# A change to a kernel

A Trainium2 kernel in raw Bass. Each change is traced through the code before it is run; then its result is given, and at the end why.

## The inputs

From the reference program:

~~~python
kernel_name = 'mk_early_fusion_d1_tok_img4096_r4_01d379'
~~~

The reference program's inputs, by name, type and shape:

~~~text
x: float32 [4, 128, 64, 2]
txt: float32 [4, 512, 1024]
L0_tok_log_dt: float32 [128]
L0_tok_B: float32 [128, 64, 2]
L0_tok_inv_A_real: float32 [128, 64]
L0_tok_A_imag: float32 [128, 64]
L0_attn_W_in: float32 [4096, 1024]
L0_attn_conv_w: float32 [2048, 4]
L0_attn_conv_b: float32 [2048]
L0_attn_Wx: float32 [96, 2048]
L0_attn_dt_ln_w: float32 [64]
L0_attn_b_ln_w: float32 [16]
L0_attn_c_ln_w: float32 [16]
L0_attn_Wdt: float32 [2048, 64]
L0_attn_dt_bias: float32 [2048]
L0_attn_A: float32 [2048, 16]
L0_attn_D_param: float32 [2048]
L0_attn_W_out: float32 [1024, 2048]
L0_ffn_A_w: float32 [512, 1024]
L0_ffn_B_w: float32 [1024, 512]
L0_ffn_Wq_w: float32 [16, 1024]
L0_ffn_keys: float32 [64, 16]
~~~

## The kernel

This version passes the check below. Parts that the changes do not touch are left out, as marked.

~~~python
import numpy as np
from contextlib import ExitStack
import concourse.bass as bass
from concourse import mybir
P = 128
F32 = mybir.dt.float32
F32R = mybir.dt.float32r
ALU = mybir.AluOpType
ACT = mybir.ActivationFunctionType
AX = mybir.AxisListType.X
B = 4
HS, NS = 128, 64
L = 1024
KC = L // P
TOK = 640
TT = TOK // P
HALF = TOK // 2
D = 2048
DC = D // P
N = 16
R = 64
RBC = R + 2 * N
TAPS = 4
E = 64
RANK = 8
RD = 16
BN = E * RANK
MC = BN // P
NA, NB1, NB2 = 16, 8, 8
NV = NA + NB1 + NB2
TWO_PI_HI = 6.28125
TWO_PI_MID = 0.0019350051879882812
TWO_PI_LO = 2 * np.pi - TWO_PI_HI - TWO_PI_MID
ROUND = 1.5 * 2.0 ** 23
PI_MAX = 3.1415925
LN_EPS = 1e-5
RMS_EPS = 1e-6
def tokens_part(nc, a, sem):
    with ExitStack() as ctx:
        sb = lambda name, shape: ctx.enter_context(nc.sbuf_tensor(name, shape, F32))
# ... lines 41 to 56 left out
        ps = [ctx.enter_context(nc.psum_tensor(f"t_ps{g}", [P, 8, 64], F32)) for g in range(8)]
# ... lines 58 to 67 left out
        def _(sp):
            n = 0
            for half in range(2):
                rows = slice(64 * half, 64 * half + 64)
                for dst, src in ((aim, a["aimT"]), (iar, a["iarT"]), (br, a["brT"]), (bi, a["biT"])):
                    sp.dma_start(dst[rows, :], src).then_inc(ld, 16)
                sp.dma_start(cr[rows, :, :], a["crT"]).then_inc(ld, 16)
                sp.dma_start(ci[rows, :, :], a["ciT"]).then_inc(ld, 16)
                n += 6
            sp.dma_start(ldt[:, :], a["log_dt"].partition_broadcast(P)).then_inc(ld, 16)
            sp.dma_start(cst[:, :], a["cst"]).then_inc(ld, 16)
            assert n + 2 == 14
            sp.wait_ge(ev, 8)
            for hh in range(2):
                for c in range(B):
                    p0 = 64 * hh + NA * c
                    dst = a["h_all"][c, 64 * hh:64 * hh + 64, :].rearrange("h (a b) -> a h b", a=NA)
                    sp.dma_start(dst, kout[p0:p0 + NA, :, :]).then_inc(st, 16)
            for c in range(B):
                sp.dma_start(a["h_all"][c, P:TOK, :], a["txt"][c]).then_inc(st, 16)
            sp.wait_ge(st, 16 * 12)
# ... lines 89 to 92 left out
        def _(act):
            act.wait_ge(ld, 16 * 14)
            act.activation(small["dt"][:], ldt[:], ACT.Exp).then_inc(ac, 1)
            act.activation(small["are"][:], iar[:], ACT.Exp).then_inc(ac, 1)
            act.wait_ge(dv, marks_mag)
            act.activation(mag[:], mag[:], ACT.Exp).then_inc(ac, 1)
            for x, (t, m) in enumerate(((own, marks_arg[0]), (swp, marks_arg[1]))):
                act.wait_ge(dv, m)
                act.activation(t[:], t[:], ACT.Sin).then_inc(ac, 1)
# ... lines 102 to 187 left out
        def _(pe):
            pe.wait_ge(dv, marks["w"])
            for g in range(8):
                for x in range(8):
                    for hh in range(2):
                        h = 64 * hh + 8 * g + x
                        last = pe.matmul(ps[g][64 * hh:64 * hh + 64, x, :], w[:, h, :], e2[:, h, :],
                                         start=True, stop=True)
                last.then_inc(mm, 1)
CREDIT = 4
DMA = 16
RING_A, RING_U, RING_C = 4, 2, 3
SHARE = 4
def done(count):
    return count + CREDIT
def stored(count):
    return DMA * count + DMA
def over_chunks(eng, body):
    with eng.Fori(0, DC // 2 - 1) as c2:
        for place in range(2):
            body(2 * c2 + place, place, c2, False)
    for place in range(2):
        body(DC - 2 + place, place, DC // 2 - 1, place == 1)
def newton_step(dve, v, r, t, eps, counter, at):
    dve.scalar_tensor_tensor(out=t, in0=v, scalar=eps, in1=r, op0=ALU.add, op1=ALU.mult).then_inc(counter, 1)
    dve.wait_ge(counter, done(at + 1))
    dve.tensor_tensor(t, t, r, ALU.mult).then_inc(counter, 1)
    dve.wait_ge(counter, done(at + 2))
    dve.tensor_scalar(t, t, -0.5, 1.5, ALU.mult, ALU.add).then_inc(counter, 1)
    dve.wait_ge(counter, done(at + 3))
    dve.tensor_tensor(r, r, t, ALU.mult).then_inc(counter, 1)
    dve.wait_ge(counter, done(at + 4))
def row(t, i):
    return t[bass.ds(i, 1)].squeeze(0)
def mixer_part(nc, a, sem):
    with ExitStack() as ctx:
        sb = lambda name, shape: ctx.enter_context(nc.sbuf_tensor(name, shape, F32))
        pair = lambda name: [sem(f"{name}{x}") for x in range(2)]
        b_bc, c_bc = sb("b_bc", [P, N, TOK]), sb("c_bc", [P, N, TOK])
        xnT = sb("xnT", [P, 2, KC, TOK])
        decay = sb("decay", [P, RING_A, TOK])
# ... lines 229 to 245 left out
        conv_b, dt_bias, d_par = (vec[:, DC * x:DC * x + DC] for x in range(3))
        ln_w = sb("ln_w", [P, RBC])
        ident = sb("ident_sb", [P, P])
        h_t = sb("h_t", [P, 2, L])
        stats = sb("stats", [P, 2, 2, 6])
        mv = sb("mv", [P, 4])
        ssm = sb("ssm", [P, TT, RBC])
        ssm_ms = sb("ssm_ms", [P, 3, TT])
        ssm_r = sb("ssm_r", [P, 3, TT])
        ssm_t = sb("ssm_t", [P, 3, TT])
        inv_count = sb("inv_count", [P, 3, TT])
        consts = sb("consts", [P, 3])
        zero = sb("zero", [1, P])
        bank_pair = lambda name: ctx.enter_context(nc.psum_tensor(name, [P, 2, 512], F32))
        y_ps, g0, state_ps = bank_pair("y_ps"), bank_pair("g0"), bank_pair("state_ps")
        state = state_ps[:].rearrange("p x t -> p (x t)")[:, 0:TOK]
        g1 = ctx.enter_context(nc.psum_tensor("g1", [P, 512], F32))
        ssm_ps = ctx.enter_context(nc.psum_tensor("ssm_ps", [P, 512], F32))
        cst_ld, ht_ld, bc_st = sem("cst_ld"), pair("ht_ld"), sem("bc_st")
        wu_ld, wg_ld, wdt_ld, uy_ld = pair("wu_ld"), pair("wg_ld"), pair("wdt_ld"), pair("uy_ld")
        bc_ld = [sem(f"bc_ld{g}") for g in range(4)]
        u_st, y_st = sem("u_st"), sem("y_st")
        names = ("setup ln_bn ln_stat ln_root ln_newton ln_xn ln_tr ln_cp u_mm u_raw u_tap u_conv u_sig u_act wx_mm "
                 "rms_dve rms_root ssm_tr ssm_cp dl_mm dl_act dl_add du_ok g_mm g_act g_sig "
                 "exp_ok drive_ok drive_own scan_ok prod_ok sum_ok y_half y_gate y_ok").split()
        counters = [sem(n) for n in names]
        (setup, ln_bn, ln_stat, ln_root, ln_newton, ln_xn, ln_tr, ln_cp, u_mm, u_raw, u_tap, u_conv, u_sig, u_act, wx_mm,
         rms_dve, rms_root, ssm_tr, ssm_cp, dl_mm, dl_act, dl_add, du_ok, g_mm, g_act, g_sig,
         exp_ok, drive_ok, drive_own, scan_ok, prod_ok, sum_ok, y_half, y_gate, y_ok) = counters
        with nc.Block() as credits:
            @credits.gpsimd
            def _(pool):
                for s in counters:
                    pool.sem_inc(s, CREDIT)
                for s in (u_st, y_st):
                    pool.sem_inc(s, DMA)
        block = ctx.enter_context(nc.Block())
        v2 = lambda t: t.rearrange("p (x t) -> p x t", x=2)
        hv = lambda t: t[:, :, 0:HALF]
        half = lambda x: slice(HALF * x, HALF * x + HALF)
        RMS_STEPS = 14
        first_banks = (g0, y_ps)
        def pool_drives(i, n):
            return (N - N // SHARE) * i + n + 1 - (n + 1) // SHARE
        def own_drives(i, n):
            return N // SHARE * i + (n + 1) // SHARE
        @block.sync
        def _(sp):
            for dst, src in ((w_x[:], a["w_x"]), (a_par[:], a["A"]), (conv_w[:], a["conv_w"]),
# ... lines 295 to 300 left out
            def load_wu(c, place, j):
                sp.wait_ge(u_mm, done(j - 1))
                sp.dma_start(w_u[:, place], row(a["w_u"], c)).then_inc(wu_ld[place], DMA)
            def load_slot(c, place, i):
                sp.wait_ge(dl_mm, done(i - 1))
                sp.dma_start(w_dt[:, place], row(a["w_dt"], c)).then_inc(wdt_ld[place], DMA)
                sp.wait_ge(g_mm, done(2 * i - 2))
                sp.dma_start(w_g[:, place], row(a["w_g"], c)).then_inc(wg_ld[place], DMA)
                sp.wait_ge(y_st, stored(i - 1))
                sp.dma_start(u_y[:, place], row(a["u_scr"], i)).then_inc(uy_ld[place], DMA)
            def store_u(j):
                sp.wait_ge(u_act, done(j + 1))
                sp.dma_start(row(a["u_scr"], j), u_new[:]).then_inc(u_st, DMA)
            def store_y(b, c, place, i):
                sp.wait_ge(y_ok, done(i + 1))
                dst = a["y_scr"][TT * b:TT * b + TT, :, bass.ds(c, 1), :].squeeze(2).rearrange("t p k -> p t k")
                sp.dma_start(dst, u_y[:, place].rearrange("p (t k) -> p t k", t=TT)).then_inc(y_st, DMA)
            def broadcast_bc(b):
                sp.wait_ge(ssm_cp, done(2 * (b + 1)))
                sp.dma_start(a["bc_scr"][b], ssmT[R:RBC, :]).then_inc(bc_st, DMA)
                sp.wait_ge(bc_st, DMA * (b + 1))
                for g in range(4):
                    lo, hi = 4 * g, 4 * g + 4
                    k = N * (DC * b - 1) + hi
                    if b:
                        sp.wait_ge(drive_ok, done(pool_drives(DC * b - 1, hi - 1)))
                        sp.wait_ge(prod_ok, done(k))
                    sp.dma_start(b_bc[:, lo:hi, :], a["bc_scr"][b, lo:hi, :].partition_broadcast(P)).then_inc(bc_ld[g], DMA)
                    sp.dma_start(c_bc[:, lo:hi, :],
                                 a["bc_scr"][b, N + lo:N + hi, :].partition_broadcast(P)).then_inc(bc_ld[g], DMA)
            load_wu(0, 0, 0)
            load_wu(1, 1, 1)
            with sp.Fori(0, DC // 2 - 1) as c2:
                for place in range(2):
                    c = 2 * c2 + place
                    load_wu(c + 2, place, c + 2)
                    store_u(c)
            for c in range(DC - 2, DC):
                store_u(c)
            sp.wait_ge(u_st, stored(DC))
            load_slot(0, 0, 0)
            load_wu(0, 0, DC)
            broadcast_bc(0)
            for b in range(B):
                ahead = b + 1 < B
                def slot(c, place, c2, last, b=b, ahead=ahead):
                    i = c + DC * b
                    if not last:
                        load_slot(c + 1, 1 - place, i + 1)
                        if ahead:
                            load_wu(c + 1, 1 - place, i + DC + 1)
                    if ahead:
                        store_u(i + DC)
                    if ahead and last:
                        sp.wait_ge(u_st, stored(DC * (b + 2)))
                        load_slot(0, 0, DC * (b + 1))
                        if b + 2 < B:
                            load_wu(0, 0, DC * (b + 2))
                        broadcast_bc(b + 1)
                    store_y(b, c, place, i)
                over_chunks(sp, slot)
            sp.wait_ge(y_st, stored(DC * B))
        @block.scalar
        def _(act):
            def load_h(b, t):
                act.wait_ge(ln_tr, done(TT * b + t - 1))
                act.dma_start(h_t[:, (TT * b + t) % 2], a["h_all"][b, P * t:P * t + P, :]).then_inc(ht_ld[(TT * b + t) % 2], DMA)
            def root(k):
                act.wait_ge(ln_stat, done(k + 1))
                act.activation(mv[:, 3:4], mv[:, 1:2], ACT.Ln, bias=consts[:, 0:1]).then_inc(ln_root, 1)
                act.wait_ge(ln_root, done(2 * k + 1))
                act.activation(mv[:, 2:3], mv[:, 3:4], ACT.Exp, scale=-0.5).then_inc(ln_root, 1)
            def layer_norm(b):
                load_h(b, 0)
                load_h(b, 1)
                root(TT * b)
                for t in range(TT):
                    k = TT * b + t
                    if t + 1 < TT:
                        root(k + 1)
                    act.wait_ge(ln_tr, done(k + 1))
                    act.copy(xnT[:, b % 2, :, P * t:P * t + P],
                             first_banks[k % 2][:].rearrange("p x (k t) -> p (x k) t", t=P)).then_inc(ln_cp, 1)
                    if t + 2 < TT:
                        load_h(b, t + 2)
            def u_out(c, j, bank):
                act.wait_ge(u_mm, done(j + 1))
                act.wait_ge(u_act, done(j))
                act.copy(v2(raw[:, TAPS - 1:]), hv(bank)).then_inc(u_raw, 1)
                act.wait_ge(wx_mm, done(j))
                act.wait_ge(u_st, stored(j))
                act.activation(v2(u_new[:]), hv(bank), ACT.Identity, bias=conv_b[:, bass.ds(c, 1)],
                               scale=conv_w[:, bass.ds(c * TAPS + TAPS - 1, 1)]).then_inc(u_tap, 1)
            def sigmoid(t, x, counter, at):
                act.activation(t, x, ACT.Exp, scale=-1.0).then_inc(counter, 1)
# ... lines 396 to 398 left out
                act.activation(t, t, ACT.Exp, scale=-1.0).then_inc(counter, 1)
            def u_sigmoid(j):
                act.wait_ge(u_conv, done(3 * j + 3))
                sigmoid(raw[:, TAPS - 1:], u_new[:], u_sig, 3 * j)
            def softplus(step, c, place, i, y_used):
                bias = dt_bias[:, bass.ds(c, 1)]
                if step == 0:
                    act.wait_ge(dl_mm, done(i + 1))
                    act.wait_ge(du_ok, done(i - 1))
                    act.wait_ge(dl_add, done(i))
                    act.wait_ge(y_ok, done(y_used))
                    act.activation(v2(delta[:, place]), hv(g0), ACT.Relu, bias=bias).then_inc(dl_act, 1)
                    act.activation(v2(sp_tmp[:]), hv(g0), ACT.Abs, bias=bias).then_inc(dl_act, 1)
                elif step == 1:
                    act.wait_ge(dl_act, done(4 * i + 2))
                    act.activation(sp_tmp[:], sp_tmp[:], ACT.Exp, scale=-1.0).then_inc(dl_act, 1)
                else:
                    act.wait_ge(dl_act, done(4 * i + 3))
                    act.activation(sp_tmp[:], sp_tmp[:], ACT.Ln, bias=consts[:, 2:3]).then_inc(dl_act, 1)
            def gate(x, i):
                act.wait_ge(g_mm, done(2 * i + x + 1))
                act.wait_ge(y_gate, done(i))
                act.copy(s_gate[:, half(x)], g1[:, 0:HALF]).then_inc(g_act, 1)
            def gate_sigmoid(i, steps):
                act.wait_ge(g_act, done(2 * i + 2))
# ... lines 424 to 430 left out
            def ssm_out(b):
                act.wait_ge(ssm_tr, done(b + 1))
                act.copy(ssmT[:, 0:4 * P], g0[0:RBC, 0, :]).then_inc(ssm_cp, 1)
                act.copy(ssmT[:, 4 * P:], g0[0:RBC, 1, 0:P]).then_inc(ssm_cp, 1)
            act.preload_act_table_set("natural_log_exp_and_others")
            act.wait_ge(setup, done(7))
            act.wait_ge(cst_ld, DMA * 10)
            layer_norm(0)
            with act.Fori(0, DC // 2) as c2:
                for place in range(2):
                    c = 2 * c2 + place
                    u_out(c, c, first_banks[place])
                    u_sigmoid(c)
            ssm_root(0)
            ssm_out(0)
            for b in range(B):
                ahead = b + 1 < B
                for step in range(3):
                    softplus(step, 0, 0, DC * b, DC * b)
                if ahead:
                    layer_norm(b + 1)
                def slot(c, place, c2, last, b=b, ahead=ahead):
                    i = c + DC * b
                    finish = ahead and last
                    for n in range(N):
                        k = N * i + n
                        if n == 0:
                            act.wait_ge(dl_add, done(i + 1))
                        act.wait_ge(scan_ok, done(k - RING_A + 1))
                        act.activation(decay[:, n % RING_A], delta[:, place], ACT.Exp,
                                       scale=a_par[:, bass.ds(c * N + n, 1)]).then_inc(exp_ok, 1)
                        if n == (6 if finish else 8) and ahead:
                            u_out(c, i + DC, g0)
                        if n == (9 if finish else 13):
                            gate(0, i)
                        if 12 <= n < 15 and not last:
                            softplus(n - 12, c + 1, 1 - place, i + 1, i)
                        if n == (11 if finish else 15) and ahead:
                            u_sigmoid(i + DC)
                        if n == 15 and finish:
                            ssm_root(b + 1)
                    gate(1, i)
                    gate_sigmoid(i, i + 1 if last else i + 2)
                    if finish:
                        ssm_out(b + 1)
                over_chunks(act, slot)
        @block.gpsimd
        def _(pool):
            def silu(j):
                pool.wait_ge(u_sig, done(3 * j + 3))
                pool.tensor_tensor(u_new[:], u_new[:], raw[:, TAPS - 1:], ALU.mult).then_inc(u_act, 1)
            with pool.Fori(0, DC) as c:
                silu(c)
            for b in range(B):
                ahead = b + 1 < B
                def slot(c, place, c2, last, b=b, ahead=ahead):
                    i = c + DC * b
                    finish = ahead and last
                    for n in range(N):
                        k = N * i + n
                        if n == 0:
                            pool.wait_ge(du_ok, done(i + 1))
                        if n % 4 == 0:
                            pool.wait_ge(bc_ld[n // 4], 2 * DMA * (b + 1))
                        if n == 12 and finish:
                            silu(i + DC)
                        if n % SHARE == SHARE - 1:
                            continue
                        pool.wait_ge(scan_ok, done(k - RING_U + 1))
                        pool.tensor_tensor(drive[:, n % RING_U], du[:, place], b_bc[:, n], ALU.mult).then_inc(drive_ok, 1)
                    if ahead and not last:
                        silu(i + DC)
                over_chunks(pool, slot)
        @block.vector
        def _(dve):
            def moments(k):
                dve.wait_ge(ht_ld[k % 2], DMA * (k // 2 + 1))
                for x in range(2):
                    dve.bn_stats(stats[:, k % 2, x], h_t[:, k % 2, 512 * x:512 * x + 512]).then_inc(ln_bn, 1)
            def gather(k):
                dve.wait_ge(ln_bn, done(2 * k + 2))
                dve.wait_ge(ln_xn, done(k))
                dve.bn_aggr(mv[:, 0:2], stats[:, k % 2].rearrange("p x s -> p (x s)")).then_inc(ln_stat, 1)
            def layer_norm(b):
                moments(TT * b)
                gather(TT * b)
                for k in range(TT * b, TT * b + TT):
                    more = k + 1 < TT * b + TT
                    if more:
                        moments(k + 1)
                    dve.wait_ge(ln_root, done(2 * k + 2))
                    newton_step(dve, mv[:, 1:2], mv[:, 2:3], mv[:, 3:4], LN_EPS, ln_newton, 4 * k)
                    dve.tensor_scalar(h_t[:, k % 2], h_t[:, k % 2], mv[:, 0:1], mv[:, 2:3],
                                      ALU.subtract, ALU.mult).then_inc(ln_xn, 1)
                    if more:
                        gather(k + 1)
            def conv(s, c, j):
                if s == 0:
                    dve.wait_ge(u_raw, done(j + 1))
                    dve.wait_ge(u_tap, done(j + 1))
                else:
                    dve.wait_ge(u_conv, done(3 * j + s))
                lo = TAPS - 2 - s
                dve.scalar_tensor_tensor(out=u_new[:], in0=raw[:, lo:lo + TOK],
                                         scalar=conv_w[:, bass.ds(c * TAPS + TAPS - 2 - s, 1)], in1=u_new[:],
                                         op0=ALU.mult, op1=ALU.add).then_inc(u_conv, 1)
            def step_size(place, i, uses):
                dve.wait_ge(dl_act, done(4 * i + 4))
                dve.tensor_tensor(delta[:, place], delta[:, place], sp_tmp[:], ALU.add).then_inc(dl_add, 1)
                dve.wait_ge(dl_add, done(i + 1))
                dve.wait_ge(uy_ld[place], DMA * uses)
                dve.tensor_tensor(du[:, place], delta[:, place], u_y[:, place], ALU.mult).then_inc(du_ok, 1)
            parts = ((0, R), (R, R + N), (R + N, RBC))
            def ssm_squares(b):
                at = RMS_STEPS * b
                dve.wait_ge(wx_mm, done(DC * (b + 1)))
                dve.tensor_copy(ssm[:].rearrange("p t r -> p (t r)"), ssm_ps[:, 0:TT * RBC]).then_inc(rms_dve, 1)
                dve.wait_ge(rms_dve, done(at + 1))
                dve.wait_ge(ln_tr, done(TT * (b + 1)))
                sq = h_t[:, 0, 0:TT * RBC].rearrange("p (t r) -> p t r", r=RBC)
                dve.tensor_tensor(sq, ssm[:], ssm[:], ALU.mult).then_inc(rms_dve, 1)
                dve.wait_ge(rms_dve, done(at + 2))
                for x, (lo, hi) in enumerate(parts):
                    dve.tensor_reduce(ssm_ms[:, x], sq[:, :, lo:hi], AX, ALU.add).then_inc(rms_dve, 1)
                dve.wait_ge(rms_dve, done(at + 5))
                dve.tensor_tensor(ssm_ms[:], ssm_ms[:], inv_count[:], ALU.mult).then_inc(rms_dve, 1)
            def ssm_scale(b):
# ... lines 558 to 564 left out
                dve.tensor_tensor(ssm[:], ssm[:], ln_w[:].unsqueeze(1).broadcast_to([P, TT, RBC]), ALU.mult).then_inc(rms_dve, 1)
            dve.memset(consts[:, 0:1], LN_EPS).then_inc(setup, 1)
            dve.memset(consts[:, 1:2], RMS_EPS).then_inc(setup, 1)
            dve.memset(consts[:, 2:3], 1.0).then_inc(setup, 1)
            dve.memset(inv_count[:, 0], 1.0 / R).then_inc(setup, 1)
            dve.memset(inv_count[:, 1:3], 1.0 / N).then_inc(setup, 1)
            dve.memset(zero[:], 0.0).then_inc(setup, 1)
            dve.memset(raw[:, 0:TAPS - 1], 0.0).then_inc(setup, 1)
            dve.wait_ge(cst_ld, DMA * 10)
            dve.wait_ge(setup, done(7))
            layer_norm(0)
            with dve.Fori(0, DC // 2) as c2:
                for place in range(2):
                    for s in range(TAPS - 1):
                        conv(s, 2 * c2 + place, 2 * c2 + place)
            ssm_squares(0)
            ssm_scale(0)
            for b in range(B):
                ahead = b + 1 < B
                step_size(0, DC * b, DC // 2 * b + 1)
                if ahead:
                    layer_norm(b + 1)
                def slot(c, place, c2, last, b=b, ahead=ahead):
                    i = c + DC * b
                    finish = ahead and last
                    def product(n):
                        k = N * i + n
                        dve.wait_ge(scan_ok, done(k + 1))
                        dve.wait_ge(sum_ok, done(k - RING_C + 1))
                        dve.tensor_tensor(prod[:, n % RING_C], state, c_bc[:, n], ALU.mult).then_inc(prod_ok, 1)
                    for n in range(N):
                        k = N * i + n
                        s0 = n - (6 if finish else 9)
                        if 0 <= s0 < 3 and ahead:
                            conv(s0, c, i + DC)
                        if n == 13 and finish:
                            ssm_squares(b + 1)
                        if n == 15 and finish:
                            ssm_scale(b + 1)
                        if n == 15 and not last:
                            step_size(1 - place, i + 1, c2 + (DC // 2 * b + 1 + place))
                        if n % 4 == 0:
                            dve.wait_ge(bc_ld[n // 4], 2 * DMA * (b + 1))
                        own = n % SHARE == SHARE - 1
                        if own:
                            dve.tensor_tensor(drive[:, n % RING_U], du[:, place], b_bc[:, n], ALU.mult).then_inc(drive_own, 1)
                        if n:
                            product(n - 1)
                        if own:
                            dve.wait_ge(drive_own, done(own_drives(i, n)))
                        else:
                            dve.wait_ge(drive_ok, done(pool_drives(i, n)))
                        dve.wait_ge(exp_ok, done(k + 1))
                        dve.wait_ge(prod_ok, done(k))
                        dve.tensor_tensor_scan(state, decay[:, n % RING_A], drive[:, n % RING_U], 0.0,
                                               ALU.mult, ALU.add).then_inc(scan_ok, 1)
                    product(N - 1)
                    dve.wait_ge(sum_ok, done(N * i + N))
                    dve.scalar_tensor_tensor(out=v2(u_y[:, place]), in0=v2(u_y[:, place]), scalar=d_par[:, bass.ds(c, 1)],
                                             in1=hv(y_ps), op0=ALU.mult, op1=ALU.add).then_inc(y_half, 1)
                    dve.wait_ge(y_half, done(i + 1))
                    dve.wait_ge(g_act, done(2 * i + 2))
                    dve.tensor_tensor(u_y[:, place], u_y[:, place], s_gate[:], ALU.mult).then_inc(y_gate, 1)
                    dve.wait_ge(y_gate, done(i + 1))
                    dve.wait_ge(g_sig, done(3 * i + 3))
                    dve.tensor_tensor(u_y[:, place], u_y[:, place], sp_tmp[:], ALU.mult).then_inc(y_ok, 1)
                over_chunks(dve, slot)
        @block.tensor
        def _(pe):
            def layer_norm(b):
                for t in range(TT):
                    k = TT * b + t
                    bank = first_banks[k % 2]
                    pe.wait_ge(ln_xn, done(k + 1))
                    pe.wait_ge(ln_cp, done(k - 1))
                    if t == 0 and b:
                        pe.wait_ge(dl_act, done(4 * DC * (b - 1) + 4))
                        pe.wait_ge(y_half, done(DC * (b - 1)))
                    for m in range(KC):
                        last = pe.transpose(bank[:, m // 4, P * (m % 4):P * (m % 4) + P], h_t[:, k % 2, P * m:P * m + P], ident[:])
                    last.then_inc(ln_tr, 1)
            def u_step(m, place, bank, xn):
                for x in range(2):
                    last = pe.matmul(bank[:, x, 0:HALF], w_u[:, place, m, :], xnT[:, xn, m, half(x)],
                                     start=(m == 0), stop=(m == KC - 1))
                if m == KC - 1:
                    last.then_inc(u_mm, 1)
            def u_first(place, c, uses):
                pe.wait_ge(wu_ld[place], DMA * uses)
                pe.wait_ge(u_tap, done(c - 1))
                for m in range(KC):
                    u_step(m, place, first_banks[place], 0)
            def gate_step(s, place, xn):
# ... lines 658 to 661 left out
                if m == KC - 1:
                    last.then_inc(g_mm, 1)
            def clear_ssm():
                pe.matmul(ssm_ps[:, 0:TT * RBC], zero[:], w_x[0:1, 0:TT * RBC], start=True, stop=False, skip_group_check=True)
            def wx(c, j):
                pe.wait_ge(u_act, done(j + 1))
                for t in range(TT):
                    last = pe.matmul(ssm_ps[:, RBC * t:RBC * t + RBC], u_new[:, P * t:P * t + P], w_x[:, bass.ds(c * RBC, RBC)],
                                     start=False, stop=False, skip_group_check=True)
                last.then_inc(wx_mm, 1)
            def ssm_transpose(b):
                pe.wait_ge(rms_dve, done(RMS_STEPS * (b + 1)))
                pe.wait_ge(u_tap, done(DC * (b + 1)))
                for t in range(TT):
                    last = pe.transpose(g0[0:RBC, t // 4, P * (t % 4):P * (t % 4) + P], ssm[:, t, :], ident[:])
                last.then_inc(ssm_tr, 1)
            def step_product(place, i, uses):
                pe.wait_ge(wdt_ld[place], DMA * uses)
                for x in range(2):
                    last = pe.matmul(g0[:, x, 0:HALF], w_dt[:, place, :], ssmT[0:R, half(x)], start=True, stop=True)
                last.then_inc(dl_mm, 1)
            pe.wait_ge(cst_ld, DMA * 10)
            pe.wait_ge(setup, done(7))
            layer_norm(0)
            clear_ssm()
            pe.wait_ge(ln_cp, done(TT))
            u_first(0, 0, 1)
            with pe.Fori(0, DC // 2 - 1) as c2:
                for place in range(2):
                    u_first(1 - place, 2 * c2 + place + 1, c2 + 1 + place)
                    wx(2 * c2 + place, 2 * c2 + place)
            u_first(1, DC - 1, DC // 2)
            wx(DC - 2, DC - 2)
            wx(DC - 1, DC - 1)
            ssm_transpose(0)
            for b in range(B):
                ahead = b + 1 < B
                pe.wait_ge(ssm_cp, done(2 * (b + 1)))
                step_product(0, DC * b, DC // 2 * b + 1)
                if ahead:
                    layer_norm(b + 1)
                    pe.wait_ge(rms_dve, done(RMS_STEPS * b + 1))
                    clear_ssm()
                    pe.wait_ge(ln_cp, done(TT * (b + 2)))
                def slot(c, place, c2, last, b=b, ahead=ahead):
                    i = c + DC * b
                    j = i + DC
                    finish = ahead and last
                    for n in range(N):
                        k = N * i + n
                        if n == 0 and ahead:
                            pe.wait_ge(wu_ld[place], DMA * (c2 + (DC // 2 * (b + 1) + 1)))
                            pe.wait_ge(dl_act, done(4 * i + 4))
                        if ahead:
                            for m in ((2 * n, 2 * n + 1) if finish else range(3) if n == 0 else (n + 2,)):
# ... lines 717 to 719 left out
                        if g == 0:
                            pe.wait_ge(wg_ld[place], DMA * (c2 + (DC // 2 * b + 1)))
                            pe.wait_ge(g_act, done(2 * i))
                        if g == KC // 2:
# ... lines 724 to 746 left out
def output_part(nc, a, sem):
    TILES = B * TT
    with ExitStack() as ctx:
        sb = lambda name, shape: ctx.enter_context(nc.sbuf_tensor(name, shape, F32))
        pair = lambda name: [sem(f"{name}{x}") for x in range(2)]
        split = lambda name, shape: [ctx.enter_context(nc.sbuf_tensor(f"{name}_{x}", shape, F32R)) for x in ("hi", "lo")]
# ... lines 753 to 755 left out
        ident = sb("o_ident", [P, P])
# ... lines 757 to 760 left out
        xnT = sb("o_xnT", [P, KC, P])
        stage = (h[:, 0], h[:, 1], xn[:], xnT[:].rearrange("p k t -> p (k t)"))
# ... lines 763 to 766 left out
        carrier = sb("carrier", [P, 5])
        scal = sb("scal", [P, 4])
        stats, mv, eps = sb("o_stats", [P, 2, 6]), sb("o_mv", [P, 4]), sb("o_eps", [P, 1])
        psum = lambda name, shape: ctx.enter_context(nc.psum_tensor(name, shape, F32))
# ... lines 771 to 776 left out
        counters = [sem(n) for n in names]
# ... lines 778 to 781 left out
            def _(pool):
                for s in counters:
                    pool.sem_inc(s, CREDIT)
                for s in out_st:
                    pool.sem_inc(s, DMA)
        block = ctx.enter_context(nc.Block())
        SEL = 9
        def over_tiles(eng, body):
            with eng.Fori(0, TILES // 2 - 1) as q2:
                for place in range(2):
# ... lines 792 to 795 left out
        def _(sp):
            def load(q):
                sp.wait_ge(y_lo_ok, done(q))
                sp.dma_start(y_raw[:], row(a["y_scr"], q)).then_inc(y_ld, DMA)
            def load_h(q, place, uses):
                sp.wait_ge(out_st[place], stored(uses))
                sp.dma_start(h[:, place], row(a["h_rows"], q)).then_inc(h_ld[place], DMA)
            load(0)
            sp.dma_start(ident[:], a["ident"]).then_inc(ld, DMA)
            for c in range(DC):
                sp.wait_ge(w_lo_ok, done(c - len(stage) + 1))
                sp.dma_start(stage[c % len(stage)], a["w_out"][:, c, :]).then_inc(stage_ld[c % len(stage)], DMA)
            for dst, src in ((w_q[:], a["w_q"]), (w_a[:], a["w_a"]), (keys[:], a["keysT"]), (w_b[:], a["w_b"])):
                sp.dma_start(dst, src).then_inc(ld, DMA)
            sp.wait_ge(w_lo_ok, done(DC))
            load_h(0, 0, 0)
            def tile(q, place, q2, last):
                if not last:
                    load(q + 1)
                    load_h(q + 1, 1 - place, q2 if place == 0 else q2 + 1)
                sp.wait_ge(out_ok, done(q + 1))
                sp.dma_start(row(a["out"], q), h[:, place]).then_inc(out_st[place], DMA)
            over_tiles(sp, tile)
            for s in out_st:
                sp.wait_ge(s, stored(TILES // 2))
        @block.tensor
        def _(pe):
# ... lines 823 to 870 left out
        def _(act):
            def root(q):
                act.wait_ge(o_stat, done(q + 1))
                act.activation(mv[:, 2:3], mv[:, 1:2], ACT.Ln, bias=eps[:]).then_inc(o_root, 1)
                act.wait_ge(o_root, done(2 * q + 1))
                act.activation(mv[:, 3:4], mv[:, 2:3], ACT.Exp, scale=-0.5).then_inc(o_root, 1)
            act.preload_act_table_set("natural_log_exp_and_others")
            act.wait_ge(o_setup, done(1))
            def split_y(q):
                act.wait_ge(y_ld, DMA * (q + 1))
                act.wait_ge(o_mm, done(q))
                act.copy(y_hi[:], y_raw[:]).then_inc(y_hi_ok, 1)
            split_y(0)
            for c in range(DC):
                act.wait_ge(stage_ld[c % len(stage)], DMA * (c // len(stage) + 1))
                act.copy(w_hi[:, c], stage[c % len(stage)]).then_inc(w_hi_ok, 1)
            root(0)
            def tile(q, place, q2, last):
                if not last:
                    split_y(q + 1)
                act.wait_ge(xt_mm, done(q + 1))
                act.wait_ge(z_mm, done(q))
                act.copy(xnT[:].rearrange("p k t -> p (k t)"), t_ps[:]).then_inc(xt_cp, 1)
                act.wait_ge(q_mm, done(q + 1))
                act.copy(qT[:], s_ps[0:RD, 0:P]).then_inc(q_cp, 1)
                act.wait_ge(sel, done(SEL * q + 3))
                act.activation(ex[:], score[:], ACT.Exp, bias=scal[:, 0:1]).then_inc(sel_exp, 1)
                act.wait_ge(zt_mm, done(q + 1))
                act.wait_ge(f_mm, done(q))
                act.copy(zgT[:].rearrange("p m t -> p (m t)"), t_ps[:, 0:BN]).then_inc(zt_cp, 1)
                if not last:
                    root(q + 1)
            over_tiles(act, tile)
# ... lines 904 to 965 left out
def build(nc, a):
    with ExitStack() as ctx:
        sem = lambda name: ctx.enter_context(nc.semaphore(name))
# ... lines 969 to 1006 left out
def kernel(**inputs):
    import concourse.bacc as bacc
    from concourse.bass_utils import run_bass_kernel_spmd
    nc = bacc.Bacc("TRN2", target_bir_lowering=False, num_devices=1)
    arrays = layouts({k: np.asarray(v) for k, v in inputs.items()})
    a = {k: nc.dram_tensor(f"in_{k}", v.shape, F32, kind="ExternalInput").ap() for k, v in arrays.items()}
    for name, shape in (("h_all", [B, TOK, L]), ("u_scr", [B * DC, P, TOK]), ("y_scr", [B * TT, P, DC, P]),
                        ("bc_scr", [B, 2 * N, TOK])):
        a[name] = nc.dram_tensor(name, shape, F32, kind="Internal").ap()
    out = nc.dram_tensor("out", [B, TOK, L], F32, kind="ExternalOutput").ap()
    tiles = lambda t: t.rearrange("b (t p) l -> (b t) p l", p=P)
    a["h_rows"], a["out"] = tiles(a["h_all"]), tiles(out)
    build(nc, a)
    r = run_bass_kernel_spmd(nc, [{f"in_{k}": v for k, v in arrays.items()}], core_ids=[0])
    return r.results[0]["out"]
~~~

## The check

Each version is built for the chip and then run in the instruction-level simulator with its race detector on. The run must end, and the outputs must be finite and agree with the reference within bounds. A version can fail by a data race, a semaphore race, a deadlock, NaN or inf, wrong values, a read of memory that it has not written, or a refusal by the build. The simulator fills memory that was never written with NaN and refuses most reads of bytes that still belong to an earlier tile. The race detector takes semaphore waits and drains, with what follows from them, as order. Queue order serves between TensorE's matmuls and transposes, except in the row-tile case below; on another engine it does not order a compute instruction's write after an earlier compute instruction's read, whatever the distance. It also counts as data races, when nothing orders them, two engines on one PSUM bank and 32-partition quadrant, reads included; two matmuls from different row tiles of one tiling mode into one bank and quadrant; and two Pool instructions in which different Q7 cores both read or both write the same 16 partitions, the cores being counted from each operand's start partition. A wait on an engine's compute instruction covers its earlier compute instructions. Most reads of SBUF or PSUM bytes last written under another tensor's name are refused, padding included.

## Change 1, to the kernel above

~~~diff
--- before.py
+++ after.py
@@ -249,6 +249,7 @@
         h_t = sb("h_t", [P, 2, L])
         stats = sb("stats", [P, 2, 2, 6])
         mv = sb("mv", [P, 4])
+        carrier = sb("ln_carrier", [P, 1])
         ssm = sb("ssm", [P, TT, RBC])
         ssm_ms = sb("ssm_ms", [P, 3, TT])
         ssm_r = sb("ssm_r", [P, 3, TT])
@@ -261,23 +262,27 @@
         state = state_ps[:].rearrange("p x t -> p (x t)")[:, 0:TOK]
         g1 = ctx.enter_context(nc.psum_tensor("g1", [P, 512], F32))
         ssm_ps = ctx.enter_context(nc.psum_tensor("ssm_ps", [P, 512], F32))
+        h_first = b_bc[:].rearrange("p n t -> p (n t)")
+        xn_out = decay[:].rearrange("p a t -> p (a t)")
         cst_ld, ht_ld, bc_st = sem("cst_ld"), pair("ht_ld"), sem("bc_st")
+        h0_ld = [sem(f"h0_ld{t}") for t in range(TT)]
+        xn_st, xn_ld = pair("xn_st"), sem("xn_ld")
         wu_ld, wg_ld, wdt_ld, uy_ld = pair("wu_ld"), pair("wg_ld"), pair("wdt_ld"), pair("uy_ld")
         bc_ld = [sem(f"bc_ld{g}") for g in range(4)]
         u_st, y_st = sem("u_st"), sem("y_st")
         names = ("setup ln_bn ln_stat ln_root ln_newton ln_xn ln_tr ln_cp u_mm u_raw u_tap u_conv u_sig u_act wx_mm "
                  "rms_dve rms_root ssm_tr ssm_cp dl_mm dl_act dl_add du_ok g_mm g_act g_sig "
-                 "exp_ok drive_ok drive_own scan_ok prod_ok sum_ok y_half y_gate y_ok").split()
+                 "exp_ok drive_ok drive_own scan_ok prod_ok sum_ok y_half y_gate y_ok ln_carried").split()
         counters = [sem(n) for n in names]
         (setup, ln_bn, ln_stat, ln_root, ln_newton, ln_xn, ln_tr, ln_cp, u_mm, u_raw, u_tap, u_conv, u_sig, u_act, wx_mm,
          rms_dve, rms_root, ssm_tr, ssm_cp, dl_mm, dl_act, dl_add, du_ok, g_mm, g_act, g_sig,
-         exp_ok, drive_ok, drive_own, scan_ok, prod_ok, sum_ok, y_half, y_gate, y_ok) = counters
+         exp_ok, drive_ok, drive_own, scan_ok, prod_ok, sum_ok, y_half, y_gate, y_ok, ln_carried) = counters
         with nc.Block() as credits:
             @credits.gpsimd
             def _(pool):
                 for s in counters:
                     pool.sem_inc(s, CREDIT)
-                for s in (u_st, y_st):
+                for s in (u_st, y_st, *xn_st):
                     pool.sem_inc(s, DMA)
         block = ctx.enter_context(nc.Block())
         v2 = lambda t: t.rearrange("p (x t) -> p x t", x=2)
@@ -285,6 +290,14 @@
         half = lambda x: slice(HALF * x, HALF * x + HALF)
         RMS_STEPS = 14
         first_banks = (g0, y_ps)
+        def h_at(k, place):
+            return h_first[:, L * k:L * k + L] if place is None else h_t[:, place]
+        def over_first(eng, body):
+            with eng.Fori(0, DC // 2 - 2) as c2:
+                for place in range(2):
+                    body(2 * c2 + place, place, c2, True)
+            for c in range(DC - 4, DC):
+                body(c, c % 2, c // 2, c + TT < B * TT)
         def pool_drives(i, n):
             return (N - N // SHARE) * i + n + 1 - (n + 1) // SHARE
         def own_drives(i, n):
@@ -328,6 +341,11 @@
                     sp.dma_start(b_bc[:, lo:hi, :], a["bc_scr"][b, lo:hi, :].partition_broadcast(P)).then_inc(bc_ld[g], DMA)
                     sp.dma_start(c_bc[:, lo:hi, :],
                                  a["bc_scr"][b, N + lo:N + hi, :].partition_broadcast(P)).then_inc(bc_ld[g], DMA)
+            def load_xn(b):
+                for t in range(TT):
+                    sp.dma_start(xnT[:, b % 2, :, P * t:P * t + P], a["xn_scr"][TT * b + t]).then_inc(xn_ld, DMA)
+            for t in range(TT):
+                sp.dma_start(h_at(t, None), row(a["h_rows"], t)).then_inc(h0_ld[t], DMA)
             load_wu(0, 0, 0)
             load_wu(1, 1, 1)
             with sp.Fori(0, DC // 2 - 1) as c2:
@@ -340,6 +358,9 @@
             sp.wait_ge(u_st, stored(DC))
             load_slot(0, 0, 0)
             load_wu(0, 0, DC)
+            sp.wait_ge(xn_st[0], stored((B * TT - TT) // 2))
+            sp.wait_ge(xn_st[1], stored((B * TT - TT + 1) // 2))
+            load_xn(1)
             broadcast_bc(0)
             for b in range(B):
                 ahead = b + 1 < B
@@ -356,33 +377,29 @@
                         load_slot(0, 0, DC * (b + 1))
                         if b + 2 < B:
                             load_wu(0, 0, DC * (b + 2))
+                            sp.wait_ge(g_mm, done(2 * DC * (b + 1)))
+                            load_xn(b + 2)
                         broadcast_bc(b + 1)
                     store_y(b, c, place, i)
                 over_chunks(sp, slot)
             sp.wait_ge(y_st, stored(DC * B))
         @block.scalar
         def _(act):
-            def load_h(b, t):
-                act.wait_ge(ln_tr, done(TT * b + t - 1))
-                act.dma_start(h_t[:, (TT * b + t) % 2], a["h_all"][b, P * t:P * t + P, :]).then_inc(ht_ld[(TT * b + t) % 2], DMA)
+            def load_h(k, place):
+                act.wait_ge(ln_tr, done(k - 1))
+                act.dma_start(h_t[:, place], row(a["h_rows"], k)).then_inc(ht_ld[place], DMA)
             def root(k):
                 act.wait_ge(ln_stat, done(k + 1))
                 act.activation(mv[:, 3:4], mv[:, 1:2], ACT.Ln, bias=consts[:, 0:1]).then_inc(ln_root, 1)
                 act.wait_ge(ln_root, done(2 * k + 1))
                 act.activation(mv[:, 2:3], mv[:, 3:4], ACT.Exp, scale=-0.5).then_inc(ln_root, 1)
-            def layer_norm(b):
-                load_h(b, 0)
-                load_h(b, 1)
-                root(TT * b)
-                for t in range(TT):
-                    k = TT * b + t
-                    if t + 1 < TT:
-                        root(k + 1)
-                    act.wait_ge(ln_tr, done(k + 1))
-                    act.copy(xnT[:, b % 2, :, P * t:P * t + P],
-                             first_banks[k % 2][:].rearrange("p x (k t) -> p (x k) t", t=P)).then_inc(ln_cp, 1)
-                    if t + 2 < TT:
-                        load_h(b, t + 2)
+            def norm_out(k, place, uses):
+                act.wait_ge(ln_tr, done(k + 1))
+                act.wait_ge(xn_st[place], stored(uses))
+                act.copy(xn_out[:, L * place:L * place + L].rearrange("p (x k) -> p x k", x=2), state_ps[:]).then_inc(ln_cp, 1)
+                act.wait_ge(ln_cp, done(k + 1))
+                act.dma_start(row(a["xn_scr"], k), xn_out[:, L * place:L * place + L].rearrange("p (k t) -> p k t", t=P)
+                              ).then_inc(xn_st[place], DMA)
             def u_out(c, j, bank):
                 act.wait_ge(u_mm, done(j + 1))
                 act.wait_ge(u_act, done(j))
@@ -435,20 +452,34 @@
             act.preload_act_table_set("natural_log_exp_and_others")
             act.wait_ge(setup, done(7))
             act.wait_ge(cst_ld, DMA * 10)
-            layer_norm(0)
-            with act.Fori(0, DC // 2) as c2:
-                for place in range(2):
-                    c = 2 * c2 + place
-                    u_out(c, c, first_banks[place])
-                    u_sigmoid(c)
+            load_h(TT, TT % 2)
+            load_h(TT + 1, (TT + 1) % 2)
+            root(0)
+            for t in range(TT):
+                if t + 1 < TT:
+                    root(t + 1)
+                act.wait_ge(ln_tr, done(t + 1))
+                act.copy(xnT[:, 0, :, P * t:P * t + P],
+                         first_banks[t % 2][:].rearrange("p x (k t) -> p (x k) t", t=P)).then_inc(ln_cp, 1)
+            def first(c, place, c2, norm):
+                k = c + TT
+                u_out(c, c, first_banks[place])
+                if norm:
+                    root(k)
+                u_sigmoid(c)
+                if norm:
+                    norm_out(k, 1 - place, c2)
+                    if not isinstance(c, int) or k + 2 < B * TT:
+                        load_h(k + 2, 1 - place)
+            over_first(act, first)
+            for s in range(2):
+                act.wait_ge(xn_st[s], stored((B * TT - TT + s) // 2))
             ssm_root(0)
             ssm_out(0)
             for b in range(B):
                 ahead = b + 1 < B
                 for step in range(3):
                     softplus(step, 0, 0, DC * b, DC * b)
-                if ahead:
-                    layer_norm(b + 1)
                 def slot(c, place, c2, last, b=b, ahead=ahead):
                     i = c + DC * b
                     finish = ahead and last
@@ -503,27 +534,19 @@
                 over_chunks(pool, slot)
         @block.vector
         def _(dve):
-            def moments(k):
-                dve.wait_ge(ht_ld[k % 2], DMA * (k // 2 + 1))
+            def moments(k, place):
                 for x in range(2):
-                    dve.bn_stats(stats[:, k % 2, x], h_t[:, k % 2, 512 * x:512 * x + 512]).then_inc(ln_bn, 1)
-            def gather(k):
+                    dve.bn_stats(stats[:, 0 if place is None else place, x],
+                                 h_at(k, place)[:, 512 * x:512 * x + 512]).then_inc(ln_bn, 1)
                 dve.wait_ge(ln_bn, done(2 * k + 2))
                 dve.wait_ge(ln_xn, done(k))
-                dve.bn_aggr(mv[:, 0:2], stats[:, k % 2].rearrange("p x s -> p (x s)")).then_inc(ln_stat, 1)
-            def layer_norm(b):
-                moments(TT * b)
-                gather(TT * b)
-                for k in range(TT * b, TT * b + TT):
-                    more = k + 1 < TT * b + TT
-                    if more:
-                        moments(k + 1)
-                    dve.wait_ge(ln_root, done(2 * k + 2))
-                    newton_step(dve, mv[:, 1:2], mv[:, 2:3], mv[:, 3:4], LN_EPS, ln_newton, 4 * k)
-                    dve.tensor_scalar(h_t[:, k % 2], h_t[:, k % 2], mv[:, 0:1], mv[:, 2:3],
-                                      ALU.subtract, ALU.mult).then_inc(ln_xn, 1)
-                    if more:
-                        gather(k + 1)
+                dve.tensor_copy(carrier[:], stats[:, 0, 0, 0:1]).then_inc(ln_carried, 1)
+                dve.bn_aggr(mv[:, 0:2], stats[:, 0 if place is None else place].rearrange("p x s -> p (x s)")).then_inc(ln_stat, 1)
+            def normalize(k, place):
+                dve.wait_ge(ln_root, done(2 * k + 2))
+                newton_step(dve, mv[:, 1:2], mv[:, 2:3], mv[:, 3:4], LN_EPS, ln_newton, 4 * k)
+                dve.tensor_scalar(h_at(k, place), h_at(k, place), mv[:, 0:1], mv[:, 2:3],
+                                  ALU.subtract, ALU.mult).then_inc(ln_xn, 1)
             def conv(s, c, j):
                 if s == 0:
                     dve.wait_ge(u_raw, done(j + 1))
@@ -546,7 +569,7 @@
                 dve.wait_ge(wx_mm, done(DC * (b + 1)))
                 dve.tensor_copy(ssm[:].rearrange("p t r -> p (t r)"), ssm_ps[:, 0:TT * RBC]).then_inc(rms_dve, 1)
                 dve.wait_ge(rms_dve, done(at + 1))
-                dve.wait_ge(ln_tr, done(TT * (b + 1)))
+                dve.wait_ge(ln_tr, done(TT * B))
                 sq = h_t[:, 0, 0:TT * RBC].rearrange("p (t r) -> p t r", r=RBC)
                 dve.tensor_tensor(sq, ssm[:], ssm[:], ALU.mult).then_inc(rms_dve, 1)
                 dve.wait_ge(rms_dve, done(at + 2))
@@ -572,18 +595,25 @@
             dve.memset(raw[:, 0:TAPS - 1], 0.0).then_inc(setup, 1)
             dve.wait_ge(cst_ld, DMA * 10)
             dve.wait_ge(setup, done(7))
-            layer_norm(0)
-            with dve.Fori(0, DC // 2) as c2:
-                for place in range(2):
-                    for s in range(TAPS - 1):
-                        conv(s, 2 * c2 + place, 2 * c2 + place)
+            for t in range(TT):
+                dve.wait_ge(h0_ld[t], DMA)
+                moments(t, None)
+                normalize(t, None)
+            def first(c, place, c2, norm):
+                k = c + TT
+                if norm:
+                    dve.wait_ge(ht_ld[1 - place], DMA * (c2 + 1))
+                    moments(k, 1 - place)
+                for s in range(TAPS - 1):
+                    conv(s, c, c)
+                if norm:
+                    normalize(k, 1 - place)
+            over_first(dve, first)
             ssm_squares(0)
             ssm_scale(0)
             for b in range(B):
                 ahead = b + 1 < B
                 step_size(0, DC * b, DC // 2 * b + 1)
-                if ahead:
-                    layer_norm(b + 1)
                 def slot(c, place, c2, last, b=b, ahead=ahead):
                     i = c + DC * b
                     finish = ahead and last
@@ -631,18 +661,11 @@
                 over_chunks(dve, slot)
         @block.tensor
         def _(pe):
-            def layer_norm(b):
-                for t in range(TT):
-                    k = TT * b + t
-                    bank = first_banks[k % 2]
-                    pe.wait_ge(ln_xn, done(k + 1))
-                    pe.wait_ge(ln_cp, done(k - 1))
-                    if t == 0 and b:
-                        pe.wait_ge(dl_act, done(4 * DC * (b - 1) + 4))
-                        pe.wait_ge(y_half, done(DC * (b - 1)))
-                    for m in range(KC):
-                        last = pe.transpose(bank[:, m // 4, P * (m % 4):P * (m % 4) + P], h_t[:, k % 2, P * m:P * m + P], ident[:])
-                    last.then_inc(ln_tr, 1)
+            def norm_transpose(k, place, bank):
+                pe.wait_ge(ln_xn, done(k + 1))
+                for m in range(KC):
+                    last = pe.transpose(bank[:, m // 4, P * (m % 4):P * (m % 4) + P], h_at(k, place)[:, P * m:P * m + P], ident[:])
+                last.then_inc(ln_tr, 1)
             def u_step(m, place, bank, xn):
                 for x in range(2):
                     last = pe.matmul(bank[:, x, 0:HALF], w_u[:, place, m, :], xnT[:, xn, m, half(x)],
@@ -682,27 +705,29 @@
                 last.then_inc(dl_mm, 1)
             pe.wait_ge(cst_ld, DMA * 10)
             pe.wait_ge(setup, done(7))
-            layer_norm(0)
+            for t in range(TT):
+                pe.wait_ge(ln_cp, done(t - 1))
+                norm_transpose(t, None, first_banks[t % 2])
             clear_ssm()
             pe.wait_ge(ln_cp, done(TT))
             u_first(0, 0, 1)
-            with pe.Fori(0, DC // 2 - 1) as c2:
-                for place in range(2):
-                    u_first(1 - place, 2 * c2 + place + 1, c2 + 1 + place)
-                    wx(2 * c2 + place, 2 * c2 + place)
-            u_first(1, DC - 1, DC // 2)
-            wx(DC - 2, DC - 2)
-            wx(DC - 1, DC - 1)
+            def first(c, place, c2, norm):
+                if not isinstance(c, int) or c + 1 < DC:
+                    u_first(1 - place, c + 1, c2 + 1 + place)
+                wx(c, c)
+                if norm:
+                    pe.wait_ge(ln_cp, done(c + TT))
+                    norm_transpose(c + TT, 1 - place, state_ps)
+            over_first(pe, first)
             ssm_transpose(0)
             for b in range(B):
                 ahead = b + 1 < B
                 pe.wait_ge(ssm_cp, done(2 * (b + 1)))
                 step_product(0, DC * b, DC // 2 * b + 1)
                 if ahead:
-                    layer_norm(b + 1)
                     pe.wait_ge(rms_dve, done(RMS_STEPS * b + 1))
                     clear_ssm()
-                    pe.wait_ge(ln_cp, done(TT * (b + 2)))
+                    pe.wait_ge(xn_ld, TT * DMA * (b + 1))
                 def slot(c, place, c2, last, b=b, ahead=ahead):
                     i = c + DC * b
                     j = i + DC
@@ -805,13 +830,16 @@
             for c in range(DC):
                 sp.wait_ge(w_lo_ok, done(c - len(stage) + 1))
                 sp.dma_start(stage[c % len(stage)], a["w_out"][:, c, :]).then_inc(stage_ld[c % len(stage)], DMA)
+            sp.wait_ge(w_lo_ok, done(DC - len(stage) + 1))
+            load_h(0, 0, 0)
             for dst, src in ((w_q[:], a["w_q"]), (w_a[:], a["w_a"]), (keys[:], a["keysT"]), (w_b[:], a["w_b"])):
                 sp.dma_start(dst, src).then_inc(ld, DMA)
+            load(1)
             sp.wait_ge(w_lo_ok, done(DC))
-            load_h(0, 0, 0)
             def tile(q, place, q2, last):
                 if not last:
-                    load(q + 1)
+                    if not isinstance(q, int):
+                        load(q + 2)
                     load_h(q + 1, 1 - place, q2 if place == 0 else q2 + 1)
                 sp.wait_ge(out_ok, done(q + 1))
                 sp.dma_start(row(a["out"], q), h[:, place]).then_inc(out_st[place], DMA)
@@ -1011,7 +1039,7 @@
     arrays = layouts({k: np.asarray(v) for k, v in inputs.items()})
     a = {k: nc.dram_tensor(f"in_{k}", v.shape, F32, kind="ExternalInput").ap() for k, v in arrays.items()}
     for name, shape in (("h_all", [B, TOK, L]), ("u_scr", [B * DC, P, TOK]), ("y_scr", [B * TT, P, DC, P]),
-                        ("bc_scr", [B, 2 * N, TOK])):
+                        ("bc_scr", [B, 2 * N, TOK]), ("xn_scr", [B * TT, P, KC, P])):
         a[name] = nc.dram_tensor(name, shape, F32, kind="Internal").ap()
     out = nc.dram_tensor("out", [B, TOK, L], F32, kind="ExternalOutput").ap()
     tiles = lambda t: t.rearrange("b (t p) l -> (b t) p l", p=P)
~~~

### Trace

1. Hunks in order.
 - Mixer allocations: `carrier` [P,1]; views `h_first` on `b_bc` and `xn_out` on `decay`; semaphores `h0_ld` (5), `xn_st` (pair), `xn_ld`, counter `ln_carried`. `xn_st` gets a DMA credit.
 - Helpers `h_at` and `over_first`.
 - SP: five loads into `h_first`; `load_xn` from `xn_scr` into `xnT`; waits on `xn_st` and `g_mm`.
 - ACT: `load_h(k, place)`, `norm_out` (copy from `state_ps`, store to `xn_scr`), new prologue and `first` loop; `layer_norm` removed.
 - DVE: `moments` merged with `gather`, `normalize`, new `first` loop; `ssm_squares` waits for `ln_tr` at `TT * B`.
 - PE: `norm_transpose`, first loop, and `xn_ld` in place of an `ln_cp` wait.
 - Output SP: `load_h(0, 0, 0)` earlier, `load(1)` and `load(q + 2)`.
 - Host: DRAM scratch `xn_scr` [20, P, 8, P].

2. Views. `h_first` uses 5 * 1024 = 5120 of the 16 * 640 = 10240 elements of `b_bc`. `xn_out` uses 2 * 1024 = 2048 of the 4 * 640 = 2560 of `decay`. Both are in bounds and keep the tensor's own name. `carrier` adds four bytes of payload per partition, so a space sum is not needed. `state_ps` is [P, 2, 512], and the copy's output is rearranged to two parts of 512, so shapes agree; ScalarE may read PSUM.

3. `carrier`. `dve.tensor_copy(carrier[:], stats[:, 0, 0, 0:1])` has no reader, and `ln_carried` has no waiter in the printed lines. Do two copies collide? The second stands behind `dve.wait_ge(ln_xn, done(k))`, which is met by an instruction after the previous copy, so a wait covers it. The read of `stats` stands behind `ln_bn` at `done(2 * k + 2)`. For tile 5 in slot 1, slot 0 holds tile 4's statistics, already written. This closes.

4. `mv` and `stats`. `bn_aggr` of tile k writes `mv[:, 0:2]` after `ln_xn` shows tile k-1 normalized. ACT's `root(k)` waits for `ln_stat` at `done(k + 1)`, and that increment follows the `ln_xn` wait, so the Newton reads of `mv[:, 2:4]` for tile k-1 are finished. The next `bn_stats` follows `normalize`, whose `ln_root` wait descends from `ln_stat`. This closes.

5. Early prologue on each engine, with numbers. Credits put every counter, `ln_tr` included, at 4, and `done(x)` is x + 4.
 - DVE: memsets, waits, then `h0_ld[0]` at 16, `moments(0, None)`: `ln_bn` needs 6 and gets it, `ln_xn` needs 4 and has it, and `ln_stat` becomes 5. Then `normalize(0, None)` waits for `ln_root` at `done(2)` = 6.
 - PE: t = 0 waits for `ln_cp` at `done(-1)` = 3, which holds, then in `norm_transpose` for `ln_xn` at `done(1)` = 5.
 - ACT: `setup`, `cst_ld`, then `load_h(TT, TT % 2)`, `load_h(TT + 1, ...)`, and only then `root(0)`.
 Does the first `load_h` let ACT through?

6. The body of `load_h` is `act.wait_ge(ln_tr, done(k - 1))`, with k = TT = 5. That is `done(4)` = 8. `ln_tr` stands at 4, so four increments are needed. The only printed increment beyond the credit is `last.then_inc(ln_tr, 1)` in `norm_transpose`, once per tile. So tiles 0 to 3 must be transposed before ACT passes this line.

7. Can PE reach those four? Tile 0 needs `ln_xn` at 5. `ln_xn` is raised by `normalize`, which stands behind `dve.wait_ge(ln_root, done(2 * k + 2))` = 6 for k = 0. `ln_root` is at its credit of 4 and is raised only by the two activations of `root`. `root(0)` is in the ACT program after both `load_h` calls. A wait on ACT's stream precedes everything behind it: the Trainium skill gives each engine its own instruction stream and calls the ScalarE queue strict FIFO, so `root(0)` cannot overtake the wait.

8. The cycle is therefore ACT (`ln_tr` 4, needs 8) on PE (`ln_xn` 4, needs 5) on DVE (`ln_root` 4, needs 6) on ACT. Could the credit have covered it? In the old code the first calls had tile indices 0 and 1, so the thresholds were `done(-1)` = 3 and `done(0)` = 4, both within the credit. The new calls start at tile 5 with the same formula, though tiles 0 to 4 now come from `h_first` and no longer use `h_t`. The credit does not cover 8. The second call would need `done(5)` = 9.

9. Could omitted lines raise `ln_tr` or `ln_root`? The printed mixer text has one `ln_tr` producer. The omitted parts named `sigmoid`, `ssm_root` and `gate_step` belong to other counters by their printed uses, and come later in program order than this wait or inside loops reached after it. SP's five `h_first` loads need no counter and do finish, but they feed only DVE's first statistics. The Pool waits on `u_sig`, raised later by ACT. Nothing outside the cycle releases it.

10. Remaining places, briefly. `xn_st`: even c uses slot 1, eight tiles, and odd c uses slot 0, seven. SP waits `stored((20 - 5) // 2)` = `stored(7)` for slot 0 and `stored(8)` for slot 1, which match. In `norm_out`, `stored(c2)` demands every earlier store of that slot, so the overwrite of `xn_out` is ordered. `xn_ld` at `TT * DMA * (b + 1)` = 80 for b = 0 equals five loads of 16, all of them, and `load_xn(b + 2)` comes after a later point of SP.

11. `over_first`: the loop covers c = 0 to 11, the tail 12 to 15. The flag `c + TT < 20` is false only for c = 15, so norms cover tiles 5 to 19. At c = 14, k + 2 = 21 is not loaded; at c = 13, k + 2 = 20 is not either. c = 12 loads tile 19. This closes. Within the loop, PE's transposes into `state_ps` wait for `ln_cp` at `done(c + TT)`, so the previous copy has left the banks.

12. Output part. `load_h(0, 0, 0)` now waits for `w_lo_ok` at `done(13)`, which covers chunk 12, the last user of `stage[0]`, that is `h[:, 0]`. `load(1)` waits for `y_lo_ok` at `done(1)`. `over_tiles`, `split_y` and the producer of `y_lo_ok` are partly left out, so nothing more is claimed there; the kernel would have to get past the mixer first.

13. Weighing. The races looked for in steps 3, 4 and 10 close on their waits. The cycle of steps 5 to 8 does not depend on timing: ACT's first `load_h` asks for four transposes that need `root(0)` behind it. It is met at the start of the mixer on every schedule, before any of the new DRAM traffic through `xn_scr`. The forecast is a deadlock.

Verdict before the run: it deadlocks (chance of passing: 3 in 100).

### Result

The version deadlocked.

~~~text
DeadlockException: Deadlock detected!
simulate(): machine quiescent with 29 timeline(s) still parked — deadlock:
  core 0 I-1131: parked on SemWait { wait: SyncWait { sync_type: semaphore, id: 138, ant_name: Some("ln_tr"), wait_mode: sem_ge_imm, wait_value: Some(8), wait_reg: None }, receive_overhead_ns: 4 }
  core 0 I-11920: parked on SemWait { wait: SyncWait { sync_type: semaphore, id: 140, ant_name: Some("u_mm"), wait_mode: sem_ge_reg, wait_value: None, wait_reg: Some("SP_tmp_465") }, receive_overhead_ns: 0 }
  core 0 I-3880: parked on SemWait { wait: SyncWait { sync_type: semaphore, id: 144, ant_name: Some("u_sig"), wait_mode: sem_ge_reg, wait_value: None, wait_reg: Some("Pool_tmp_3877") }, receive_overhead_ns: 35 }
  core 0 I-4700: parked on SemWait { wait: SyncWait { sync_type: semaphore, id: 135, ant_name: Some("ln_root"), wait_mode: sem_ge_imm, wait_value: Some(6), wait_reg: None }, receive_overhead_ns: 7 }
[cut]
~~~

## Trying a fix

Steps 6 to 8 found it: I-1131 is ACT's `load_h(TT, ...)` on `ln_tr` at 8; I-4700 is DVE's `ln_root` at 6. Tiles 5 and 6 find `h_t` unused; for later ones `norm_out(k)` already waits at `done(k + 1)`, so the wait in `load_h` can go.

~~~diff
--- before.py
+++ after.py
@@ -387,5 +387,4 @@
         def _(act):
             def load_h(k, place):
-                act.wait_ge(ln_tr, done(k - 1))
                 act.dma_start(h_t[:, place], row(a["h_rows"], k)).then_inc(ht_ld[place], DMA)
             def root(k):
~~~

ACT now reaches `root(0)`, which feeds DVE and then PE. Every `load_h(k + 2, ...)` still follows the wait for tile k's transposes in `norm_out`, which frees the same slot of `h_t`, so no reload should race. No allocation or count changes. What remains is code the deadlock hid: the round trip through `xn_scr`, PSUM handover in left-out lines, and the output part's `load(q + 2)`. The printed waits for these appear to close. Chance of passing: 86 in 100.

The patched version passed the check.

The run confirms that the deadlock is gone and that no fault behind it shows in the simulator; the patched version was not run on a chip. The patch cures the fault and gives up nothing: for tiles 5 and 6 the deleted wait guarded no earlier use of `h_t`, and for tiles 7 to 19 it repeated the one in `norm_out`. Keeping the wait and placing the first two `load_h` calls after the prologue loop would also end the cycle, but would lose the early loads. The output part's hunk was not tested alone.

## Why change 1 failed

The rule comes from the code: a wait cannot be met by work that needs a later instruction of the same stream. The Trainium skill gives each engine one stream and makes the ScalarE queue strict FIFO, so a chip would hang too (not run).

The trace in hindsight. The forecast was right, by the real cause. Steps 6 to 8 decided it, and they hold. One slip. Step 9 says the `h_first` loads "feed only DVE's first statistics"; through `h_at(t, None)` those bytes are also read by `normalize` and by PE's `norm_transpose`. The cycle is unaffected. Step 9 set aside left-out parts by their printed uses, and step 12 left `over_tiles` and the producer of `y_lo_ok` open; the patched version's run shows no fault there in the simulator. The trace named no second fault.

To carry over. When a buffer's first use moves to a later tile index, recompute every index-based reuse wait at its first call against the credit, and check whether the increments it now needs depend on later instructions of the same engine.
